# A change to a kernel

A Trainium2 kernel in raw Bass. Each change is traced through the code before it is run; then its result is given, and at the end why.

## The inputs

From the reference program:

~~~python
kernel_name = 'mk_macaron_d1_jaxref_r8_f149ac'
_drawn_inputs = setup_inputs
def setup_inputs(seed: int=0):
    np.random.seed(seed)
    _w = jnp.asarray
    def _L0_attn_setup():
        import jax, jax.numpy as jnp
        import numpy as np
        H = 512
        D = H // 4
        key = jax.random.key(seed)
        k1, k2, k3, k4, k5 = jax.random.split(key, 5)
        x = jax.random.normal(k1, (4, 512, H), dtype=jnp.float32)
        s_in = 1.0 / np.sqrt(H)
        Wqkv = jax.random.normal(k2, (H, 3 * D), dtype=jnp.float32) * s_in
        bqkv = jax.random.normal(k3, (3 * D,), dtype=jnp.float32) * 0.01
        Wo = jax.random.normal(k4, (D, H), dtype=jnp.float32) * (1.0 / np.sqrt(D))
        bo = jax.random.normal(k5, (H,), dtype=jnp.float32) * 0.01
        return {'x': x, 'Wqkv': Wqkv, 'bqkv': bqkv, 'Wo': Wo, 'bo': bo}
    _L0_attn_in = _L0_attn_setup()
    def _L0_ffn_setup():
        import jax, jax.numpy as jnp
        import numpy as np
        TOP_K = 2
        key = jax.random.key(seed)
        k0, k1, k2 = jax.random.split(key, 3)
        B, S, D, H, E = (4, 256, 512, 512, 8)
        sc = 1.0 / np.sqrt(D).astype(np.float32)
        x = jax.random.normal(k0, (B, S, D), dtype=jnp.float32)
        W_gate = jax.random.normal(k1, (D, E), dtype=jnp.float32) * sc
        b_gate = jnp.zeros((E,), dtype=jnp.float32)
        W_e = jax.random.normal(k2, (E, D, H), dtype=jnp.float32) * sc
        b_e = jnp.zeros((E, H), dtype=jnp.float32)
        return {'x': x, 'W_gate': W_gate, 'b_gate': b_gate, 'W_e': W_e, 'b_e': b_e}
    _L0_ffn_in = _L0_ffn_setup()
    _d = {'L0_attn_x': _L0_attn_in['x'], 'L0_attn_Wqkv': _L0_attn_in['Wqkv'], 'L0_attn_bqkv': _L0_attn_in['bqkv'], 'L0_attn_Wo': _L0_attn_in['Wo'], 'L0_attn_bo': _L0_attn_in['bo'], 'L0_ffn_W_gate': _L0_ffn_in['W_gate'], 'L0_ffn_b_gate': _L0_ffn_in['b_gate'], 'L0_ffn_W_e': _L0_ffn_in['W_e'], 'L0_ffn_b_e': _L0_ffn_in['b_e']}
    _x0 = _d['L0_attn_x']
    _d['L0_attn_x'] = jax.random.normal(jax.random.fold_in(jax.random.key(seed), 1), (4, 256, 512), dtype=_x0.dtype)
    del _x0
    return _d
def setup_inputs(seed=0):
    import zlib
    import numpy as np
    out = dict(_drawn_inputs(seed))
    spreads = {'L0_ffn_b_gate': (0.0, 0.1), 'L0_ffn_b_e': (0.0, 0.1)}
    factors = {'L0_attn_bqkv': 2.964, 'L0_attn_bo': 4.171}
    for name, (base, spread) in spreads.items():
        noise = np.random.default_rng([zlib.crc32(name.encode()), seed]).standard_normal(out[name].shape)
        drawn = base * np.exp(spread * noise) if base else spread * noise
        out[name] = jnp.asarray(drawn.astype(out[name].dtype))
    for name, factor in factors.items():
        out[name] = (out[name] * factor).astype(out[name].dtype)
    return out
~~~

## The kernel

This version passes the check below. Parts that the changes do not touch are left out, as marked.

~~~python
from contextlib import ExitStack
import concourse.bass as bass
from concourse import mybir
P = 128
ALU = mybir.AluOpType
ACT = mybir.ActivationFunctionType
F32 = mybir.dt.float32
F32R = mybir.dt.float32r
BF16 = mybir.dt.bfloat16
I32 = mybir.dt.int32
U32 = mybir.dt.uint32
AX_X = mybir.AxisListType.X
EPS = 1e-5
TOP_K = 2
def macaron_kernel(nc, x_in, w_qkv, b_qkv, w_o, b_o, w_gate, b_gate, w_e, b_e, out):
    B, S, H = x_in.shape
    E, _, HO = w_e.shape
    D = w_o.shape[0]
    T = B * S
    NT = T // P
    NC = H // P
    TB = S // P
    J = NT * TOP_K
    JB = TB * TOP_K
    NS = T * TOP_K // P + E - 1
    WE = NC * H
    SCALE = float(D) ** -0.5
    HALF_MEAN = 0.5 / TOP_K
    NO_PAIR = 2 * TOP_K * T
# ... lines 30 to 32 left out
    x_rows = x_in.rearrange("b s h -> (b s) h")
    out_rows = out.rearrange("b s h -> (b s) h")
    with ExitStack() as ctx:
        def sb(name, shape, dt=F32, at=ctx):
            return at.enter_context(nc.sbuf_tensor(name, shape, dt))
        def psum(name, shape):
            return ctx.enter_context(nc.psum_tensor(name, shape, F32))
        def sem(name):
            return ctx.enter_context(nc.semaphore(name))
        xn_dram = [nc.dram_tensor(f"xn_dram{f}", [T, H], F32, kind="Internal") for f in range(2)]
# ... lines 43 to 45 left out
        YB = 3
        ZB = 2
        MR = 8
        x = sb("x", [P, NT, H])
        whi = sb("whi", [P, E * WE], F32R)
        with ExitStack() as loading:
            raw = sb("raw", [P, E * WE], at=loading)
        wlo = sb("wlo", [P, E * WE], F32R)
        be_bc = sb("be_bc", [P, E * H])
        with ExitStack() as end:
            z_mid = sb("z_mid", [P, 2, TOP_K, H], at=end)
        wqkv = sb("wqkv", [P, NC, 3 * D])
        wo = sb("wo", [P, H])
        bo_bc = sb("bo_bc", [P, H])
# ... lines 60 to 62 left out
        bqk = sb("bqk", [P, 2])
        stats = sb("stats", [P, MR, 6])
# ... lines 65 to 70 stand in the diff
        top = sb("top", [P, TB, 8])
        topi = sb("topi", [P, TB, 8], U32)
        onehot = sb("onehot", [P, NT, TOP_K, E], BF16)
        ident = sb("ident", [P, P])
        before = sb("before", [P, P], BF16)
# ... lines 76 to 79 left out
        thresh = sb("thresh", [P, E, NT])
        part_id = sb("part_id", [P, 1])
        place_id = sb("place_id", [P, J])
# ... lines 83 to 85 left out
        excl = sb("excl", [P, E])
        rank_f = sb("rank_f", [P, J])
        rank_u = sb("rank_u", [P, J], U32)
        slot_r = sb("slot_r", [P, J], U32)
        rank_t = sb("rank_t", [P, J], U32)
        place_lo = sb("place_lo", [P, NS])
        place = sb("place", [P, NS], U32)
        tok = sb("tok", [P, NS], U32)
        eid_f = sb("eid_f", [1, NS])
        eid = sb("eid", [1, NS], I32)
        slot_tiles = sb("slot_tiles", [1, YB, -(-NS // YB)])
        used = sb("used", [1, YB, -(-NS // YB)])
        sent_all = sb("sent_all", [1, YB])
        sent_f = sb("sent_f", [1, YB])
        sent = sb("sent", [1, YB], I32)
# ... lines 101 to 104 left out
        with ExitStack() as shared:
            xn = sb("xn", [P, XN, H], at=shared)
# ... lines 107 to 113 stand in the diff
                passed = sb("passed", [1, NS, E], at=part)
                row_hot = sb("row_hot", [P, J, P], BF16, at=part)
                picked = sb("picked", [P, NT, TOP_K, E], at=part)
                start_t = sb("start_t", [P, J], at=part)
                slot_t = sb("slot_t", [P, J], at=part)
            with ExitStack() as part:
                xt_att = sb("xt_att", [P, NC, S], at=part)
                qk = sb("qk", [P, 2, S], at=part)
                v_ring = [sb(f"v{i}", [P, TB, D], at=part) for i in range(2)]
                prob = sb("prob", [P, TB, S], at=part)
                pt = sb("pt", [P, TB, S], at=part)
                ot = prob[:, 0, :]
                z_rows = sb("z_rows", [P, ZB, TOP_K, H], at=part)
        with ExitStack() as shared:
            xg = sb("xg", [P, XG, H], at=shared)
            xt_hi = sb("xt_hi", [P, 2, H], F32R, at=shared)
            xt_lo = sb("xt_lo", [P, 2, H], F32R, at=shared)
            ypre = sb("ypre", [P, 2, H], at=shared)
            yrow = sb("yrow", [P, YB, H], at=shared)
        with ExitStack() as shared:
            z_last = sb("z_last", [P, NT - 2 - ZB, TOP_K, H], at=shared)
# ... lines 135 to 139 left out
        y0_ps = psum("y0_ps", [P, 512])
        qk_ps = psum("qk_ps", [P, 512])
        v_ps = psum("v_ps", [P, 512])
        sp_ps = psum("sp_ps", [P, 512])
# ... lines 144 to 174 stand in the diff
        tp_copied = sem("tp_copied")
        gate_done = sem("gate_done")
# ... lines 177 to 195 left out
        scattered = [sem(f"scattered{s}") for s in range(YB)]
        z_in = [[sem(f"z_loaded{f}_{s}") for s in range((ZB, NT)[f])] for f in range(2)]
        z_first = [[sem(f"z_first{i}_{k}") for k in range(TOP_K)] for i in range(TB)]
# ... lines 199 to 220 left out
        for b in range(B):
            tp_uses += (of("att", b + 1) if b + 1 < B else []) + (of("g1", b - 1) if b else [])
            norms += (of("g1", b - 1) if b else []) + (of("att", b + 2) if b + 2 < B else [])
        norms += of("g1", B - 1)
        tp_uses += of("g1", B - 1) + [("exp1", t) for t in range(NS)]
        use_no = {u: n for n, u in enumerate(tp_uses)}
        norm_no = {u: n for n, u in enumerate(norms)}
        def xn_slot(n):
            return n if n < NT else n % XN
        def xn_at(n):
            s = xn_slot(n)
            return xn[:, s, :] if s < XN else xn_more[:, s - XN, :]
        def last_in_slot(n):
            return next((m for m in range(n - 1, -1, -1) if xn_slot(m) == xn_slot(n)), None)
# ... lines 235 to 273 stand in the diff
            sp.dma_start(bqk[:], b_qkv[0:2 * D].rearrange("(j d) -> d j", j=2),
                         allow_slow_non_contiguous=True).then_inc(att_in, 16)
            sp.dma_start(bv_bc[:], b_qkv[2 * D:3 * D].partition_broadcast(P)).then_inc(att_in, 16)
            sp.dma_start(bo_bc[:], b_o.partition_broadcast(P)).then_inc(att_in, 16)
            def wait_scatters(f):
                sp.wait_ge(sent_made, f + 1)
                counts = [sp.value_load(sent[0:1, s:s + 1], min_val=16 * (T * TOP_K // P // YB),
                                        max_val=16 * 2 * NS) for s in range(YB)]
                for s in range(YB):
                    sp.wait_ge(scattered[s], counts[s])
            def load_z(f, i):
                ring = (ZB, NT)[f]
                if f == 0 and i >= ZB:
                    sp.wait_ge(x_ffn, i - ZB + 1)
                if f and i == ZB + 2:
                    sp.wait_ge(tp_full, len(tp_uses))
                if f and i == ZB + 3:
                    sp.wait_ge(exp_done, 2 * NS)
                    sp.wait_ge(yrow_made, 2 * NS)
# ... lines 293 to 305 left out
            for i in range(NT):
                sp.wait_ge(x_ffn, NT + i + 1)
                sp.dma_start(out_rows[i * P:(i + 1) * P, :], x[:, i, :]).then_inc(out_stored, 16)
            for s in range(YB):
                sp.wait_ge(scattered[s], 16 * 2 * slot_uses(YB, s))
            sp.wait_ge(out_stored, 16 * NT)
        @block.gpsimd
        def _(pool):
            steps = [0]
            def link(ins):
                steps[0] += 1
                ins.then_inc(const_step, 1)
# ... lines 318 to 324 stand in the diff
            link(pool.memset(ones[:], 1.0))
            pool.affine_select(out=before[:], in_=ones[:], compare_op=ALU.is_gt, fill=0.0, base=0,
                               pattern=[[1, P]], channel_multiplier=-1).then_inc(const_made, 1)
            pool.memset(neg_half[:], -0.5).then_inc(const_made, 1)
            pool.iota(iota_e[:], pattern=[[1, E]], base=0, channel_multiplier=0,
                      allow_small_or_imprecise_dtypes=True).then_inc(const_made, 1)
            pool.iota(iota_r[:], pattern=[[1, P]], base=0, channel_multiplier=0,
# ... lines 332 to 339 stand in the diff
                      base=-NO_PAIR, channel_multiplier=0,
                      allow_small_or_imprecise_dtypes=True).then_inc(const_made, 1)
            pool.memset(zeros_e[:], 0.0).then_inc(const_made, 1)
            for s in range(YB):
                pool.memset(sent_all[:, s:s + 1], 16.0 * slot_uses(YB, s)).then_inc(const_made, 1)
            pool.iota(slot_tiles[:], pattern=[[1, YB], [YB, -(-NS // YB)]], base=0, channel_multiplier=0,
                      allow_small_or_imprecise_dtypes=True).then_inc(const_made, 1)
            pool.wait_ge(const_made, CONSTS)
            def deviations(kind, b):
                n = norm_no[(kind, TB * b)]
                s = n % MR
                pool.wait_ge(var_made, n // TB + 1)
                if n >= MR:
                    pool.wait_ge(xn_made, n - MR + TB)
                pool.tensor_tensor(rstd[:, s:s + TB], var_eps[:, s:s + TB], neg_half[:], ALU.pow
                                   ).then_inc(rstd_made, 1)
# ... lines 356 to 362 left out
            def scatter(f, t):
# ... lines 364 to 367 left out
                ).then_inc(scattered[t % YB], 16)
            def experts(f):
                pool.wait_ge(tok_made, f + 1)
                for s in range(NT):
                    pool.wait_ge(xn_stored[s], 16 * stores_from(s, len(norms) if f else NT))
# ... lines 373 to 385 left out
            def add_bo(b):
                for i in range(TB * b, TB * (b + 1)):
                    pool.wait_ge(xn_made, norm_no[("att", i)] + 1)
                    pool.tensor_tensor(x[:, i, :], x[:, i, :], bo_bc[:], ALU.add).then_inc(bo_added, 1)
            def attention_input(b):
                for i in range(TB * b, TB * (b + 1)):
                    sum_z(0, i)
# ... lines 393 to 400 stand in the diff
            attention_input(1)
            add_bo(0)
            add_bo(1)
            for b in range(B):
# ... lines 405 to 407 left out
                if b:
                    deviations("g1", b - 1)
# ... lines 410 to 412 left out
            deviations("g1", B - 1)
            experts(1)
            for i in SUM_END:
# ... lines 416 to 422 stand in the diff
                          allow_slow_non_contiguous=True).then_inc(gate_in, 16)
# ... lines 424 to 438 stand in the diff
                    act.activation(xt_gate[:, :, (i % TB) * P:(i % TB + 1) * P],
                                   tp_ps[n % 2][:].rearrange("p (c t) -> p c t", c=NC),
                                   ACT.Copy).then_inc(tp_copied, 1)
            def copy_logits(f, b):
# ... lines 443 to 446 left out
                act.activation(logit_t[:], gate_ps, ACT.Identity, bias=bg[:]).then_inc(gate_copied, 1)
            def copy_att(b):
                for i in range(TB * b, TB * (b + 1)):
# ... lines 450 to 453 left out
                    act.activation(xt_att[:, :, (i % TB) * P:(i % TB + 1) * P],
                                   tp_ps[n % 2][:].rearrange("p (c t) -> p c t", c=NC),
                                   ACT.Copy).then_inc(tp_copied, 1)
            def mark_partition(f):
                act.wait_ge(in_tile_made, f + 1)
                act.activation(mark[:, 0, :, :], in_tile[:], ACT.Identity, scale=part_id[:]
                               ).then_inc(mark_made, 1)
            def experts(f):
                n0 = use_no[(f"exp{f}", 0)]
                def hi_rows(t, full, done):
# ... lines 464 to 466 left out
                    act.activation(xt_hi[:, t % 2, :], tp_ps[(n0 + t) % 2][:], ACT.Copy
                                   ).then_inc(tp_copied, 1)
                def relu(t, made, sent):
                    act.wait_ge(ypre_made, made)
                    if sent is not None:
                        act.wait_ge(scattered[t % YB], sent)
                    act.activation(yrow[:, t % YB, :], ypre[:, t % 2, :], ACT.Relu,
                                   scale=HALF_MEAN).then_inc(yrow_made, 1)
                def sent(t):
                    return 16 * (f * slot_uses(YB, t % YB) + t // YB)
                def tile(t):
# ... lines 478 to 492 stand in the diff
                if b:
                    act.wait_ge(score_done, b)
                for j in range(2):
                    act.activation(qk[:, j, :], qk_ps[:, j * S:(j + 1) * S], ACT.Identity,
                                   bias=bqk[:, j:j + 1]).then_inc(qk_copied, 1)
            def softmax(b):
# ... lines 499 to 501 left out
                    act.wait_ge(x_att, TB * b)
                for q in range(TB):
# ... lines 504 to 526 stand in the diff
            copy_qk(0)
            for b in range(B):
                if b + 1 < B:
                    copy_att(b + 1)
                if b == 0:
                    for s in range(YB):
                        act.wait_ge(scattered[s], 16 * slot_uses(YB, s))
# ... lines 534 to 544 left out
                act.activation(ot, sp_ps[:, 0:S], ACT.Copy).then_inc(ot_copied, 1)
# ... lines 546 to 550 left out
            mark_partition(1)
            experts(1)
        @block.tensor
        def _(pe):
            def warm_up(n, bank=rk_ps):
# ... lines 556 to 566 stand in the diff
                    pe.wait_ge(xn_made, m + 1)
                    if n >= 2:
# ... lines 569 to 572 left out
                    for c in range(NC):
                        last = pe.transpose(tp_ps[n % 2][:, c * P:(c + 1) * P],
                                            xn_at(m)[:, c * P:(c + 1) * P], ident[:])
                    last.then_inc(tp_full, 1)
            exp_uses = {n: int(kind[-1]) * NS + t for n, (kind, t) in enumerate(tp_uses) if kind[:3] == "exp"}
# ... lines 578 to 606 left out
            def token_list(f):
                pe.wait_ge(mark_made, 2 * (f + 1))
                for j in range(J):
                    if j % JB == 0:
                        pe.wait_ge(row_hot_made, (f * J + j) // JB + 1)
# ... lines 612 to 614 left out
                warm_up(WARM[f])
            def experts(f):
# ... lines 617 to 624 left out
                def product(t, tile_no, copied, made, read):
                    e = pe.value_load(eid[0:1, bass.ds(tile_no, 1)], min_val=0, max_val=E - 1)
# ... lines 627 to 632 stand in the diff
                            pe.wait_ge(xt_made, made)
                        for c in range(NC):
                            last = pe.matmul(y_ps[t % 2][:], rows[:, t % 2, c * P:(c + 1) * P],
                                             w[:, bass.ds(e * WE + c * H, H)],
# ... lines 637 to 641 left out
                def tile(t):
# ... lines 643 to 645 left out
                        else:
                            transposes(t + 1, landed(t + 1), tp_copied, n0)
# ... lines 648 to 669 stand in the diff
                if b:
                    pe.wait_ge(qk_copied, 2 * b)
# ... lines 672 to 675 left out
                for j in range(2):
                    for c in range(NC):
                        last = pe.matmul(qk_ps[:, j * S:(j + 1) * S], wqkv[:, c, j * D:(j + 1) * D],
# ... lines 679 to 703 left out
            def mix_v(b):
                pe.wait_ge(pt_copied, b + 1)
                pe.wait_ge(v_made, b + 1)
                for k in range(TB):
                    last = pe.matmul(sp_ps[:, 0:S], v_ring[b % 2][:, k, :], pt[:, k, :],
                                     start=(k == 0), stop=(k == TB - 1))
                last.then_inc(ot_done, 1)
            def project_out(b):
# ... lines 712 to 715 left out
                for q in range(TB):
# ... lines 717 to 741 stand in the diff
            warm_up(WARM_ATT)
            pe.wait_ge(att_in, 16 * ATT_LOADS)
            transpose_xn("att", 0)
            warm_up(2)
# ... lines 746 to 777 left out
        def _(dve):
            steps = [0]
            def step(ins):
                steps[0] += 1
                ins.then_inc(dve_step, 1)
# ... lines 783 to 796 stand in the diff
                    read.append(step(dve.bn_stats(stats[:, s + i, :], x[:, TB * b + i, :])))
                for i in range(TB):
                    dve.wait_ge(dve_step, read[i])
                    last = step(dve.bn_aggr(mv[:, s + i, :], stats[:, s + i, :]))
                dve.wait_ge(dve_step, last)
                if n >= MR:
# ... lines 803 to 808 stand in the diff
                    s = n % MR
                    if last_in_slot(n) is not None:
                        dve.wait_ge(tp_full, use_no[norms[last_in_slot(n)]] + 1)
                        if stores_from(xn_slot(n), n):
                            dve.wait_ge(xn_stored[xn_slot(n)], 16 * stores_from(xn_slot(n), n))
                    dve.wait_ge(rstd_made, n // TB + 1)
                    dve.tensor_scalar(xn_at(n), x[:, i, :], mv[:, s, 0:1], rstd[:, s:s + 1],
                                      ALU.subtract, ALU.mult).then_inc(xn_made, 1)
            def choose(f, b):
                m = f * B + b
                dve.wait_ge(logit_done, m + 1)
                dve.tensor_reduce(logit[:], logit_ps[:, :, :, 0:E].rearrange("p t c e -> p t e c"), AX_X, ALU.add
                                  ).then_inc(logit_read, 1)
                dve.wait_ge(logit_read, m + 1)
                tops = [step(dve.max(top[:, i, :], logit[:, i, :])) for i in range(TB)]
                for i in range(TB):
                    dve.wait_ge(dve_step, tops[i])
                    last = step(dve.max_index(topi[:, i, :], top[:, i, :], logit[:, i, :]))
                dve.wait_ge(dve_step, last)
                dve.tensor_tensor(onehot[:, TB * b:TB * (b + 1), :, :],
                                  iota_e[:].unsqueeze(1).unsqueeze(1).broadcast_to([P, TB, TOP_K, E]),
                                  topi[:, :, 0:TOP_K].unsqueeze(3).broadcast_to([P, TB, TOP_K, E]),
                                  ALU.is_equal).then_inc(onehot_made, 1)
            def pair_columns(b):
                return slice(JB * b, JB * (b + 1))
            def pick_rank(f, b):
                tiles = slice(TB * b, TB * (b + 1))
                dve.wait_ge(rank_done, f * B + b + 1)
                dve.tensor_tensor(picked[:, tiles], onehot[:, tiles],
                                  rank[:, tiles, :].unsqueeze(2).broadcast_to([P, TB, TOP_K, E]),
                                  ALU.mult).then_inc(rank_read, 1)
# ... lines 840 to 851 left out
            def split_rank(f, b):
                pick_rank(f, b)
                dve.wait_ge(rank_read, f * (B + 1) + b + 1)
                link(sum_rank(b))
                link(rank_to_int(b))
                rank_row(b).then_inc(row_made, 1)
                step(rank_tile(b))
            def row_hots(f, b):
                dve.wait_ge(row_made, f * B + b + 1)
                dve.tensor_tensor(row_hot[:, pair_columns(b), :],
                                  iota_r[:].unsqueeze(1).broadcast_to([P, JB, P]),
                                  slot_r[:, pair_columns(b)].unsqueeze(2).broadcast_to([P, JB, P]),
                                  ALU.is_equal).then_inc(row_hot_made, 1)
            def tile_experts(f):
                link(dve.tensor_tensor(passed[:], iota_t[0:1, :].unsqueeze(2).broadcast_to([1, NS, E]),
                                       incl[0:1, :].unsqueeze(1).broadcast_to([1, NS, E]), ALU.is_ge))
                link(dve.tensor_reduce(eid_f[:], passed[:], AX_X, ALU.add))
                dve.tensor_scalar(eid[:], eid_f[:], float(E - 1), None, ALU.min).then_inc(eid_made, 1)
            def count_sent(f):
                link(dve.tensor_tensor(used[:], slot_tiles[:],
                                       incl[0:1, E - 1:E].unsqueeze(2).broadcast_to([1, YB, -(-NS // YB)]),
                                       ALU.is_lt))
                link(dve.tensor_reduce(sent_f[:], used[:], AX_X, ALU.add))
                if f == 0:
                    dve.tensor_scalar(sent[:], sent_f[:], 16.0, None, ALU.mult).then_inc(sent_made, 1)
# ... lines 877 to 883 stand in the diff
                dve.wait_ge(rank_read, (f + 1) * (B + 1))
                rank_step = step(sum_rank(B - 1))
                tile_step = step(dve.tensor_reduce(ntile[:], above[:], AX_X, ALU.add))
                dve.wait_ge(dve_step, rank_step)
                rank_step = step(rank_to_int(B - 1))
                dve.wait_ge(dve_step, tile_step)
                tile_step = step(dve.tensor_tensor_scan(incl[:], ntile[:], zeros_e[:], 0.0, ALU.add, ALU.add))
                dve.wait_ge(dve_step, rank_step)
                rank_row(B - 1).then_inc(row_made, 1)
                dve.wait_ge(dve_step, tile_step)
                tile_step = step(dve.tensor_tensor(excl[:], incl[:], ntile[:], ALU.subtract))
                rank_step = step(rank_tile(B - 1))
                dve.wait_ge(dve_step, tile_step)
                link(dve.tensor_tensor(picked[:], onehot[:], excl[:].unsqueeze(1).unsqueeze(1)
                                       .broadcast_to([P, NT, TOP_K, E]), ALU.mult))
                link(dve.tensor_reduce(start_t[:], picked[:].rearrange("p t k e -> p (t k) e"), AX_X, ALU.add))
                link(dve.tensor_tensor(slot_t[:], start_t[:], rank_t[:], ALU.add))
                dve.tensor_tensor(in_tile[:], iota_t[:].unsqueeze(1).broadcast_to([P, J, NS]),
                                  slot_t[:].unsqueeze(2).broadcast_to([P, J, NS]), ALU.is_equal
                                  ).then_inc(in_tile_made, 1)
                dve.wait_ge(in_tile_made, f + 1)
                dve.tensor_tensor(mark[:, 1, :, :], in_tile[:],
                                  place_id[:].unsqueeze(2).broadcast_to([P, J, NS]),
                                  ALU.mult).then_inc(mark_made, 1)
                row_hots(f, B - 1)
                if f == 0:
                    tile_experts(f)
                dve.wait_ge(list_done, f + 1)
                link(dve.tensor_scalar(place_lo[:], list_ps[:, 0, :], float(NO_PAIR), None, ALU.add))
                link(dve.tensor_tensor(place[:], list_ps[:, 1, :], place_lo[:], ALU.add))
# ... lines 914 to 922 stand in the diff
                    dve.wait_ge(tp_copied, copied)
                    dve.tensor_tensor(xt_lo[:, t % 2, :], tp_ps[(n0 + t) % 2][:],
                                      xt_hi[:, t % 2, :].bitcast(F32), ALU.subtract).then_inc(xt_made, 1)
                def bias(t, tile_no, done, used):
                    e = dve.value_load(eid[0:1, bass.ds(tile_no, 1)], min_val=0, max_val=E - 1)
                    dve.wait_ge(exp_done, done)
                    if used is not None:
# ... lines 930 to 949 stand in the diff
                    for k in range(TOP_K):
                        dve.wait_ge(z_first[i][k], 16)
                        done = dve.tensor_tensor(x[:, i, :], x[:, i, :], z_slot(0, i)[:, k, :], ALU.add)
                        if k + 1 < TOP_K:
                            link(done)
                    done.then_inc(x_ffn, 1)
                elif f == 0 or i in SUM_END:
                    dve.wait_ge(z_summed, NT - TB + SUM_END.index(i) + 1 if f else i - TB + 1)
                    dve.tensor_tensor(x[:, i, :], x[:, i, :], z_slot(f, i)[:, 0, :], ALU.add
                                      ).then_inc(x_ffn, 1)
                else:
                    dve.wait_ge(z_in[1][i], 16)
                    link(dve.tensor_tensor(x[:, i, :], x[:, i, :], z_slot(1, i)[:, 0, :], ALU.add))
# ... lines 963 to 968 left out
            def add_bv(b):
                dve.wait_ge(v_done, b + 1)
                if b >= 2:
                    dve.wait_ge(ot_done, b - 1)
# ... lines 973 to 1000 stand in the diff
            add_z_batch(1)
            moments("att", 1)
            normalise("att", 1)
            dve.wait_ge(att_in, 16 * ATT_LOADS)
            for s in range(YB):
                dve.wait_ge(scattered[s], 16 * slot_uses(YB, s))
            add_bv(0)
            for b in range(B):
# ... lines 1009 to 1011 left out
                link(dve.tensor_reduce(smax[:], sp_ps[:].rearrange("p (q k) -> p q k", q=TB), AX_X, ALU.max))
                dve.tensor_scalar(nmax[:], smax[:], -SCALE, None, ALU.mult).then_inc(nmax_made, 1)
# ... lines 1014 to 1033 left out
                for q in range(TB):
# ... lines 1035 to 1037 left out
                    dve.scalar_tensor_tensor(out=x[:, i, :], in0=y_ps[q][:], scalar=pinv[:, q:q + 1],
                                             in1=x[:, i, :], op0=ALU.mult, op1=ALU.add).then_inc(x_att, 1)
            dve.wait_ge(x_att, TB * B)
            moments("g1", B - 1)
            normalise("g1", B - 1)
            choose(1, B - 2)
            split_rank(1, B - 3)
            row_hots(1, B - 3)
# ... lines 1046 to 1052 stand in the diff
_INS = ['L0_attn_x', 'L0_attn_Wqkv', 'L0_attn_bqkv', 'L0_attn_Wo', 'L0_attn_bo',
        'L0_ffn_W_gate', 'L0_ffn_b_gate', 'L0_ffn_W_e', 'L0_ffn_b_e']
def kernel(**inputs):
# ... lines 1056 to 1061 left out
    for name in _INS:
        a = _np.ascontiguousarray(inputs[name])
        arrays[f"in_{name}_dram"] = a
        args.append(nc.dram_tensor(f"in_{name}_dram", a.shape, _mybir.dt.from_np(a.dtype),
                                   kind="ExternalInput").ap())
    out = nc.dram_tensor("out_0_dram", inputs['L0_attn_x'].shape, _mybir.dt.float32,
                         kind="ExternalOutput").ap()
# ... lines 1069 to 1071 left out
~~~

## The check

Each version is built for the chip and then run in the instruction-level simulator with its race detector on. The run must end, and the outputs must be finite and agree with the reference within bounds. A version can fail by a data race, a semaphore race, a deadlock, NaN or inf, wrong values, a read of memory that it has not written, or a refusal by the build. The simulator fills memory that was never written with NaN and refuses most reads of bytes that still belong to an earlier tile. The race detector takes semaphore waits and drains, with what follows from them, as order. Queue order serves between TensorE's matmuls and transposes, except in the row-tile case below; on another engine it does not order a compute instruction's write after an earlier compute instruction's read, whatever the distance. It also counts as data races, when nothing orders them, two engines on one PSUM bank and 32-partition quadrant, reads included; two matmuls from different row tiles of one tiling mode into one bank and quadrant; and two Pool instructions in which different Q7 cores both read or both write the same 16 partitions, the cores being counted from each operand's start partition. A wait on an engine's compute instruction covers its earlier compute instructions. Most reads of SBUF or PSUM bytes last written under another tensor's name are refused, padding included.

## Change 1, to the kernel above

~~~diff
--- before.py
+++ after.py
@@ -65,6 +65,7 @@
         mv = sb("mv", [P, MR, 2])
         var_eps = sb("var_eps", [P, MR])
         rstd = sb("rstd", [P, MR])
+        off = sb("off", [P, MR])
         neg_half = sb("neg_half", [P, TB])
         logit_t = sb("logit_t", [P, S])
         logit = sb("logit", [P, TB, E])
@@ -107,7 +108,6 @@
             xt_gate = sb("xt_gate", [P, NC, S], at=shared)
             with ExitStack() as part:
                 xn_more = sb("xn_more", [P, NT - XN, H], at=part)
-                ones_row = sb("ones_row", [1, P], at=part)
                 in_tile = sb("in_tile", [P, J, NS], at=part)
                 mark = sb("mark", [P, 2, J, NS], BF16, at=part)
                 above = sb("above", [P, E, NT], at=part)
@@ -144,31 +144,27 @@
         g_ps = psum("g_ps", [P, 512])
         rk_ps = psum("rk_ps", [P, 512])
         y_ps = [y0_ps, qk_ps]
-        be_ps = [y0_ps, qk_ps, v_ps, sp_ps]
         gate_ps = g_ps[:, 0:S]
         logit_ps = g_ps[:, S:S + TB * P].rearrange("p (t c q) -> p t c q", t=TB, c=NC)
         rank = rk_ps[:, 0:(NT + 1) * E].rearrange("p (t e) -> p t e", e=E)
         list_ps = g_ps[:, 0:2 * NS].rearrange("p (a t) -> p a t", a=2)
-        PE_CONSTS = 3
+        PE_CONSTS = 2
         CONSTS = 12 + YB
         ATT_LOADS = 5
-        x_in_sem = [sem(f"x_loaded{b}") for b in range(B)]
+        x_in_sem = [sem(f"x_loaded{i}") for i in range(NT)]
         gate_in = sem("gate_weights_loaded")
         gate_zeroed = sem("gate_zeroed")
-        be_in = sem("be_loaded")
+        be_in = [sem(f"be_loaded{n}") for n in range(2)]
         raw_in = [sem(f"raw_loaded{n}") for n in range(2 * E)]
         att_in = sem("attention_weights_loaded")
         const_made = sem("const_made")
         const_step = sem("const_step")
-        be_done = sem("be_done")
-        be_copied = sem("be_copied")
-        be_copied_act = sem("be_copied_act")
         hi_made = sem("hi_made")
-        lo_made_dve = sem("lo_made_dve")
-        lo_made_pool = sem("lo_made_pool")
+        lo_made = sem("lo_made")
         dve_step = sem("dve_step")
         var_made = sem("var_made")
         rstd_made = sem("rstd_made")
+        off_made = sem("off_made")
         xn_made = sem("xn_made")
         xn_stored = [sem(f"xn_stored{s}") for s in range(NT)]
         tp_full = sem("tp_full")
@@ -235,39 +231,47 @@
         def stores_from(s, upto):
             return sum(1 for n in range(upto) if xn_slot(n) == s and norms[n][0] != "att")
         SUM_END = [3, 5, 7]
-        MARK_AT = 13
-        WARM = [14, 10]
-        WARM_SPLIT = 6
+        WARM = [10, 10]
         WARM_ATT = 14
-        AHEAD = 5
-        DVE_HALVES = [1, 3, 5, 7, 12, 13, 14, 15]
-        POOL_HALVES = [n for n in range(2 * E) if n not in DVE_HALVES]
-        BE_ACT = [E - 2, E - 1]
+        HI_AHEAD = 11
+        LO_AHEAD = 5
+        LO_IN_TILE = [2, 2, 2, 2, 1, 1, 1]
+        assert LO_AHEAD + sum(LO_IN_TILE) == 2 * E
         def half(w, n):
             return w[:, n * (WE // 2):(n + 1) * (WE // 2)]
         def split_lo(eng, n, done):
             eng.wait_ge(hi_made, n + 1)
             eng.tensor_tensor(half(wlo, n), half(raw, n), half(whi, n).bitcast(F32),
                               ALU.subtract).then_inc(done, 1)
-        HEAD, STEP = 2, 6
-        LOOPS = (NS - 1 - HEAD) // STEP
-        REST = HEAD + LOOPS * STEP
+        HEADS, STEP = (E, 2), 6
+        LOOPS = [(NS - 1 - h) // STEP for h in HEADS]
+        REST = [h + n * STEP for h, n in zip(HEADS, LOOPS)]
         def slot_uses(ring, s):
             return sum(1 for t in range(NS) if t % ring == s)
         block = ctx.enter_context(nc.Block())
         @block.sync
         def _(sp):
-            for b in range(B):
-                sp.dma_start(x[:, TB * b:TB * (b + 1), :],
-                             x_rows[b * S:(b + 1) * S, :].rearrange("(t p) h -> p t h", p=P)
-                             ).then_inc(x_in_sem[b], 16)
-            for n in range(2 * E):
-                if n >= AHEAD:
-                    sp.wait_ge(hi_made, n - AHEAD + 1)
+            def load_half(n):
                 rows = w_e[n // 2].rearrange("(c p) h -> p c h", p=P)
                 sp.dma_start(half(raw, n).rearrange("p (c h) -> p c h", h=H),
                              rows[:, NC // 2 * (n % 2):NC // 2 * (n % 2 + 1), :]
                              ).then_inc(raw_in[n], 16)
+            def load_be(n):
+                part = slice(n * E // 2, (n + 1) * E // 2)
+                sp.dma_start(be_bc[:, n * E * H // 2:(n + 1) * E * H // 2],
+                             b_e[part, :].rearrange("e h -> (e h)").partition_broadcast(P)
+                             ).then_inc(be_in[n], 16)
+            for i in range(NT):
+                sp.dma_start(x[:, i, :], x_rows[i * P:(i + 1) * P, :]).then_inc(x_in_sem[i], 16)
+            for n in range(E):
+                load_half(n)
+            for i in range(NT):
+                sp.wait_ge(xn_made, i + 1)
+                sp.dma_start(xn_dram[0][i * P:(i + 1) * P, :], xn_at(i)).then_inc(xn_stored[i], 16)
+            load_be(0)
+            for n in range(E, 2 * E):
+                load_half(n)
+            load_be(1)
             sp.wait_ge(gathered[XG - 1], 16)
             sp.dma_start(wqkv[:], w_qkv.rearrange("(c p) n -> p c n", p=P)).then_inc(att_in, 16)
             sp.dma_start(wo[:], w_o).then_inc(att_in, 16)
@@ -318,7 +322,6 @@
                 pool.wait_ge(const_step, steps[0])
             pool.memset(wg[:], 0.0).then_inc(gate_zeroed, 1)
             pool.memset(bg[:], 0.0).then_inc(gate_zeroed, 1)
-            pool.memset(ones_row[:], 1.0).then_inc(const_made, 1)
             link(pool.memset(ident[:], 0.0))
             pool.affine_select(out=ident[:], in_=ident[:], compare_op=ALU.not_equal, fill=1.0, base=0,
                                pattern=[[-1, P]], channel_multiplier=1).then_inc(const_made, 1)
@@ -332,8 +335,9 @@
                       allow_small_or_imprecise_dtypes=True).then_inc(const_made, 1)
             pool.iota(iota_t[:], pattern=[[1, NS]], base=0, channel_multiplier=0,
                       allow_small_or_imprecise_dtypes=True).then_inc(const_made, 1)
-            pool.iota(thresh[:], pattern=[[0, E], [P, NT]], base=0, channel_multiplier=0,
-                      allow_small_or_imprecise_dtypes=True).then_inc(const_made, 1)
+            link(pool.iota(thresh[:], pattern=[[0, E], [P, NT]], base=0, channel_multiplier=0,
+                           allow_small_or_imprecise_dtypes=True))
+            pool.memset(thresh[:, :, 0:1], -1.0).then_inc(const_made, 1)
             pool.iota(part_id[:], pattern=[[0, 1]], base=0, channel_multiplier=1,
                       allow_small_or_imprecise_dtypes=True).then_inc(const_made, 1)
             pool.iota(place_id[:].rearrange("p (t k) -> p t k", k=TOP_K), pattern=[[P, NT], [T, TOP_K]],
@@ -393,8 +397,6 @@
                 deviations("att", b)
             for b in range(B):
                 deviations("g0", b)
-            for n in POOL_HALVES:
-                split_lo(pool, n, lo_made_pool)
             experts(0)
             pool.wait_ge(att_in, 16 * ATT_LOADS)
             deviations("att", 0)
@@ -416,7 +418,6 @@
                 sum_z(1, i)
         @block.scalar
         def _(act):
-            act.dma_start(be_bc[0:1, :], b_e.rearrange("(a e) h -> a (e h)", a=1)).then_inc(be_in, 16)
             act.wait_ge(gate_zeroed, 2)
             act.dma_start(wg[:, :, 0:E], w_gate.rearrange("(c p) e -> p c e", p=P)).then_inc(gate_in, 16)
             act.dma_start(bg[0:E, :], b_gate.rearrange("(e a) -> e a", a=1),
@@ -424,15 +425,20 @@
             def split_hi(n):
                 act.wait_ge(raw_in[n], 16)
                 act.activation(half(whi, n), half(raw, n), ACT.Copy).then_inc(hi_made, 1)
-            def store_xn(f, i):
-                m = norm_no[(f"g{f}", i)]
+            def store_xn(i):
+                m = norm_no[("g1", i)]
                 act.wait_ge(xn_made, m + 1)
-                act.dma_start(xn_dram[f][i * P:(i + 1) * P, :], xn_at(m)
+                act.dma_start(xn_dram[1][i * P:(i + 1) * P, :], xn_at(m)
                               ).then_inc(xn_stored[xn_slot(m)], 16)
+            def normalise(i):
+                act.wait_ge(off_made, i // TB + 1)
+                act.activation(xn_at(i), x[:, i, :], ACT.Identity, bias=off[:, i:i + 1],
+                               scale=rstd[:, i:i + 1]).then_inc(xn_made, 1)
             def copy_gate(f, b):
                 for i in range(TB * b, TB * (b + 1)):
                     n = use_no[(f"g{f}", i)]
-                    store_xn(f, i)
+                    if f:
+                        store_xn(i)
                     if f * B + b:
                         act.wait_ge(gate_done, f * B + b)
                     act.wait_ge(tp_full, n + 1)
@@ -478,15 +484,19 @@
                     if t + 1 < NS:
                         hi_rows(t + 1, n0 + t + 2, f * NS + t or None)
                     relu(t, f * NS + t + 1, sent(t) or None)
+                head, first = HEADS[f], 0 if f == 0 else 1
+                hi_left = list(range(HI_AHEAD, 2 * E)) if f == 0 else []
                 hi_rows(0, n0 + 1, None)
-                for t in range(HEAD + STEP):
+                for t in range(head + first * STEP):
                     tile(t)
-                with act.Fori(1, LOOPS) as r:
+                    if hi_left:
+                        split_hi(hi_left.pop(0))
+                with act.Fori(first, LOOPS[f]) as r:
                     for j in range(STEP):
-                        t = HEAD + j
+                        t = head + j
                         hi_rows(t + 1, r * STEP + (n0 + t + 2), r * STEP + (f * NS + t))
                         relu(t, r * STEP + (f * NS + t + 1), r * (16 * STEP // YB) + sent(t))
-                for t in range(REST, NS):
+                for t in range(REST[f], NS):
                     tile(t)
             def copy_qk(b):
                 act.wait_ge(qk_done, b + 1)
@@ -504,23 +514,24 @@
                     act.activation(prob[:, q, :], sp_ps[:, q * S:(q + 1) * S], ACT.Exp,
                                    bias=nmax[:, q:q + 1], scale=SCALE,
                                    accum_out=psumrow[:, q:q + 1]).then_inc(prob_made, 1)
+            his = list(range(HI_AHEAD))
+            for i in range(TB):
+                normalise(i)
             act.wait_ge(gate_in, 32)
             for b in range(B):
+                for i in range(TB * (b + 1), min(TB * (b + 2), NT)):
+                    normalise(i)
                 if b:
                     copy_logits(0, b - 1)
                 copy_gate(0, b)
-                for n in range(2 * b + 2 if b else 0, 2 * b + 4):
-                    split_hi(n)
+                if b:
+                    split_hi(his.pop(0))
             copy_logits(0, B - 1)
-            for n in range(2 * B + 2, MARK_AT):
+            while len(his) > 3:
+                split_hi(his.pop(0))
+            mark_partition(0)
+            for n in his:
                 split_hi(n)
-            mark_partition(0)
-            for n in range(MARK_AT, 2 * E):
-                split_hi(n)
-            for e in BE_ACT:
-                act.wait_ge(be_done, e + 1)
-                act.activation(be_bc[:, e * H:(e + 1) * H], be_ps[e % len(be_ps)][:], ACT.Copy
-                               ).then_inc(be_copied_act, 1)
             experts(0)
             act.wait_ge(att_in, 16 * ATT_LOADS)
             copy_att(0)
@@ -556,11 +567,6 @@
                 for _ in range(n):
                     pe.matmul(bank[:], ones[:], ones[:].unsqueeze(1).broadcast_to([P, 4, P]),
                               start=True, stop=True)
-            def broadcast_be(e):
-                if e >= len(be_ps):
-                    pe.wait_ge(be_copied, e - len(be_ps) + 1)
-                pe.matmul(be_ps[e % len(be_ps)][:], ones_row[:], be_bc[0:1, e * H:(e + 1) * H],
-                          start=True, stop=True).then_inc(be_done, 1)
             def transpose_xn(kind, b):
                 for i in range(TB * b, TB * (b + 1)):
                     n, m = use_no[(kind, i)], norm_no[(kind, i)]
@@ -627,6 +633,9 @@
                     pe.wait_ge(tp_copied, copied)
                     if read is not None:
                         pe.wait_ge(ypre_made, read)
+                    if f == 0 and t < E:
+                        pe.wait_ge(hi_made, 2 * (t + 1))
+                        pe.wait_ge(lo_made, 2 * (t + 1))
                     n = 0
                     for rows, w in ((xt_hi, whi), (xt_hi, wlo), (xt_lo, whi)):
                         if rows is xt_lo:
@@ -648,22 +657,16 @@
                     product(t, t, n0 + t + 1, f * NS + t + 1, f * NS + t - 1 if f or t >= 2 else None)
                 transposes(0, landed(0), tp_copied, n0 - 1)
                 pe.wait_ge(eid_made, f + 1)
-                if f == 0:
-                    warm_up(WARM_SPLIT)
-                    pe.wait_ge(lo_made_dve, len(DVE_HALVES))
-                    pe.wait_ge(lo_made_pool, len(POOL_HALVES))
-                    pe.wait_ge(be_copied, E - len(BE_ACT))
-                    pe.wait_ge(be_copied_act, len(BE_ACT))
-                for t in range(HEAD):
+                for t in range(HEADS[f]):
                     tile(t)
-                with pe.Fori(0, LOOPS) as r:
+                with pe.Fori(0, LOOPS[f]) as r:
                     for j in range(STEP):
-                        t = HEAD + j
+                        t = HEADS[f] + j
                         transposes(t + 1, r * (16 * STEP // XG) + landed(t + 1), xt_made,
                                    r * STEP + (f * NS + t))
                         product(t, r * STEP + t, r * STEP + (n0 + t + 1), r * STEP + (f * NS + t + 1),
                                 r * STEP + (f * NS + t - 1))
-                for t in range(REST, NS):
+                for t in range(REST[f], NS):
                     tile(t)
             def project_qk(b):
                 pe.wait_ge(tp_copied, use_no[("att", TB * (b + 1) - 1)] + 1)
@@ -717,25 +720,22 @@
                     pe.matmul(y_ps[q][:], ot[:, q * P:(q + 1) * P], wo[:], start=True, stop=True
                               ).then_inc(wo_done, 1)
             pe.wait_ge(const_made, PE_CONSTS)
-            warm_up(6)
-            pe.wait_ge(be_in, 16)
-            biases = list(range(E))
-            for _ in range(2):
-                broadcast_be(biases.pop(0))
+            warm_up(12)
             for b in range(B):
                 transpose_xn("g0", b)
                 if b:
                     transpose_logits(0, b - 1)
-                broadcast_be(biases.pop(0))
-                if b == 0:
+                else:
+                    warm_up(3)
                     pe.wait_ge(gate_in, 32)
                 gate(0, b)
+                warm_up(2, sp_ps)
                 if b:
                     count(0, b - 1)
-            broadcast_be(biases.pop(0))
             transpose_logits(0, B - 1)
+            warm_up(4, sp_ps)
             count(0, B - 1)
-            broadcast_be(biases.pop(0))
+            warm_up(12, sp_ps)
             token_list(0)
             experts(0)
             pe.wait_ge(z_first[0][0], 16)
@@ -783,14 +783,13 @@
                 return steps[0]
             def link(ins):
                 dve.wait_ge(dve_step, step(ins))
-            def copy_be(e):
-                dve.wait_ge(be_done, e + 1)
-                dve.tensor_copy(be_bc[:, e * H:(e + 1) * H], be_ps[e % len(be_ps)][:]).then_inc(be_copied, 1)
             def moments(kind, b):
                 n = norm_no[(kind, TB * b)]
                 s = n % MR
                 read = []
                 for i in range(TB):
+                    if kind == "g0":
+                        dve.wait_ge(x_in_sem[TB * b + i], 16)
                     if (kind, b) == ("att", 0):
                         add_z(0, i)
                         dve.wait_ge(x_ffn, i + 1)
@@ -803,6 +802,12 @@
                     dve.wait_ge(rstd_made, (n - MR) // TB + 1)
                 dve.tensor_scalar(var_eps[:, s:s + TB], mv[:, s:s + TB, 1], EPS, None,
                                   ALU.add).then_inc(var_made, 1)
+            def offsets(b):
+                s = TB * b
+                dve.wait_ge(rstd_made, b + 1)
+                dve.scalar_tensor_tensor(out=off[:, s:s + TB], in0=mv[:, s:s + TB, 0], scalar=-1.0,
+                                         in1=rstd[:, s:s + TB], op0=ALU.mult, op1=ALU.mult
+                                         ).then_inc(off_made, 1)
             def normalise(kind, b):
                 for i in range(TB * b, TB * (b + 1)):
                     n = norm_no[(kind, i)]
@@ -877,7 +882,7 @@
                 else:
                     link(dve.tensor_scalar(sent_f[:], sent_f[:], 16.0, None, ALU.mult))
                     dve.tensor_tensor(sent[:], sent_f[:], sent_all[:], ALU.add).then_inc(sent_made, 1)
-            def route(f, halves_left):
+            def route(f):
                 pick_rank(f, B - 1)
                 dve.tensor_tensor(above[:], rank[:, NT, :].unsqueeze(2).broadcast_to([P, E, NT]),
                                   thresh[:], ALU.is_gt).then_inc(rank_read, 1)
@@ -914,9 +919,8 @@
                 dve.tensor_single_scalar(tok[:], place[:], T - 1, ALU.bitwise_and).then_inc(tok_made, 1)
                 if f:
                     tile_experts(f)
-                for n in halves_left:
-                    split_lo(dve, n, lo_made_dve)
-                count_sent(f)
+                if f:
+                    count_sent(f)
             def experts(f):
                 n0 = use_no[(f"exp{f}", 0)]
                 def lo_rows(t, copied):
@@ -930,20 +934,29 @@
                         dve.wait_ge(yrow_made, used)
                     dve.tensor_tensor(ypre[:, t % 2, :], y_ps[t % 2][:],
                                       be_bc[:, bass.ds(e * H, H)], ALU.add).then_inc(ypre_made, 1)
+                halves = list(range(LO_AHEAD, 2 * E)) if f == 0 else []
                 def tile(t):
                     if t + 1 < NS:
                         lo_rows(t + 1, n0 + t + 2)
+                    if f == 0 and t < len(LO_IN_TILE):
+                        for _ in range(LO_IN_TILE[t]):
+                            split_lo(dve, halves.pop(0), lo_made)
                     bias(t, t, f * NS + t + 1, f * NS + t - 1 if f or t >= 2 else None)
                 dve.wait_ge(eid_made, f + 1)
                 lo_rows(0, n0 + 1)
-                for t in range(HEAD):
+                if f == 0:
+                    for n in range(2):
+                        dve.wait_ge(be_in[n], 16)
+                for t in range(HEADS[f]):
                     tile(t)
-                with dve.Fori(0, LOOPS) as r:
+                    if f == 0 and t == len(LO_IN_TILE):
+                        count_sent(f)
+                with dve.Fori(0, LOOPS[f]) as r:
                     for j in range(STEP):
-                        t = HEAD + j
+                        t = HEADS[f] + j
                         lo_rows(t + 1, r * STEP + (n0 + t + 2))
                         bias(t, r * STEP + t, r * STEP + (f * NS + t + 1), r * STEP + (f * NS + t - 1))
-                for t in range(REST, NS):
+                for t in range(REST[f], NS):
                     tile(t)
             def add_z(f, i):
                 if f == 0 and i < TB:
@@ -973,28 +986,27 @@
                 dve.tensor_tensor(v_ring[b % 2][:], v_ps[:, 0:TB * D].rearrange("p (t d) -> p t d", t=TB),
                                   bv_bc[:].unsqueeze(1).broadcast_to([P, TB, D]), ALU.add
                                   ).then_inc(v_made, 1)
-            biases = [e for e in range(E) if e not in BE_ACT]
             for b in range(B):
-                dve.wait_ge(x_in_sem[b], 16)
                 moments("g0", b)
                 if b:
-                    normalise("g0", b - 1)
-            normalise("g0", B - 1)
-            for _ in range(2):
-                copy_be(biases.pop(0))
+                    offsets(b - 1)
+            offsets(B - 1)
             dve.wait_ge(const_made, CONSTS)
-            todo = list(DVE_HALVES)
-            split_lo(dve, todo.pop(0), lo_made_dve)
-            for b in range(B):
-                copy_be(biases.pop(0))
-                if b:
-                    split_rank(0, b - 1)
-                choose(0, b)
-                if b + 1 < B:
-                    split_lo(dve, todo.pop(0), lo_made_dve)
-                if b:
-                    row_hots(0, b - 1)
-            route(0, todo)
+            choose(0, 0)
+            split_lo(dve, 0, lo_made)
+            choose(0, 1)
+            split_rank(0, 0)
+            row_hots(0, 0)
+            split_lo(dve, 1, lo_made)
+            choose(0, 2)
+            split_rank(0, 1)
+            row_hots(0, 1)
+            choose(0, 3)
+            split_rank(0, 2)
+            row_hots(0, 2)
+            route(0)
+            for n in range(2, LO_AHEAD):
+                split_lo(dve, n, lo_made)
             experts(0)
             moments("att", 0)
             normalise("att", 0)
@@ -1046,7 +1058,7 @@
             split_rank(1, B - 2)
             row_hots(1, B - 2)
             choose(1, B - 1)
-            route(1, [])
+            route(1)
             experts(1)
             for i in range(NT):
                 add_z(1, i)
~~~

### Trace

1. The diff, hunk by hunk.
- SBUF: adds `off` [P, MR]; removes `ones_row`.
- Constants and semaphores: removes `be_ps`. `PE_CONSTS` goes 3 to 2, while `CONSTS = 12 + YB` stands as context. `x_in_sem` becomes per tile and `be_in` a list of two. `be_done`, `be_copied` and `be_copied_act` go, the `lo_made_*` pair merges into `lo_made`, and `off_made` is new.
- Schedule numbers: `HEADS=(E, 2)`, `LOOPS` and `REST` become lists; `HI_AHEAD=11`, `LO_AHEAD=5`, `LO_IN_TILE`.
- SP: x by tile, all 16 raw halves without a throttle, first-pass `xn_dram[0]` stores, and `be_bc` by two broadcast DMAs.
- Pool: the `ones_row` memset is removed; `thresh` column 0 is set to -1 after a linked iota; the lo halves are removed.
- ACT: g0 normalisation by `activation` with `off` and `rstd`; hi halves partly inside `experts(0)`.
- PE: the bias broadcast is removed, per-tile `hi_made`/`lo_made` waits are added, warm-ups change.
- DVE: `offsets`, a new prologue order, lo halves inside tiles, `count_sent(0)` after tile 7.

2. Sizes: B=4, S=256, H=512, E=8, T=1024, NT=8, TB=2, J=16, NS=16+7=23, WE=2048, YB=3. `LOOPS` = [(22-8)//6, (22-2)//6] = [2, 3], and `REST` = [20, 20]. For f=0, tiles 0..7, then 8..13 and 14..19, then 20..22: all 23 tiles once. For f=1, tiles 0..1, three trips to 19, then 20..22. ACT with f=1 runs 2+6=8 tiles, then r=1, 2. The counts agree on PE, ACT and DVE.

3. `off`: does ACT read `rstd` and `off` after they are written? `offsets(b)` waits `rstd_made >= b+1`, reads `mv` and `rstd`, writes `off[:, 2b:2b+2]` and increments `off_made`. ACT waits `off_made >= i // TB + 1`. Tile 0 needs 1 and tile 7 needs 4. The Pool write of `rstd` reaches ACT through DVE's wait. The operands are SBUF [P, 1] scale and bias, which the Trainium skill's ScalarE page allows as per-partition operands. The ordering is sound provided Pool reaches `deviations`.

4. Weights: can product t meet an unsplit expert? The memset of `thresh[:, :, 0:1]` to -1 makes every count pass the first threshold, so `ntile >= 1` for each expert and `eid[t] <= t`. PE waits for 2(t+1) halves of each kind for t<8, which covers experts 0..t. Later tiles have all 16. The link between iota and memset waits `const_step`, so the write over a write is ordered. With at least one tile per expert, the tile total is at most 8 + floor(2047/128) = 23, which fits NS.

5. Does a circle exist over `hi_made`? Before `experts(0)`, ACT splits 0..10: one each after b=1, 2, 3, then 3..7, `mark_partition(0)`, then 8..10. Tiles 0..4 split 11..15. Product 5 needs 12, and half 11 follows relu 0. Product 7 needs 16, and half 15 follows relu 4. No circle. For lo, five precede `experts(0)`. Tile 0 splits two before bias 0, giving 7, while product 0 needs 2. Product 3 needs 8 and product 7 needs 16; after tiles 0..6 the total is 5+11=16. No circle here.

6. `count_sent(0)` runs at `t == 7`, inside `range(HEADS[0])` = 0..7, so `sent_made` does reach 1. `incl` is not rewritten until `route(1)`. Closed.

7. Constants: the removed line `pool.memset(ones_row[:], 1.0).then_inc(const_made, 1)` carried an increment. Who still waits for it? PE waits `PE_CONSTS`; Pool has `pool.wait_ge(const_made, CONSTS)`; DVE has `dve.wait_ge(const_made, CONSTS)`.
Increments in the old Pool stream, every line of which up to the wait is printed or in the diff: `ones_row` 1, `ident` 2, `before` 3, `neg_half` 4, `iota_e` 5, `iota_r` 6, `iota_t` 7, `thresh` 8, `part_id` 9, `place_id` 10, `zeros_e` 11, three `sent_all` 14, `slot_tiles` 15. `CONSTS = 12 + 3 = 15`: exact.

8. The new stream: `ident` 1, `before` 2, `neg_half` 3, `iota_e` 4, `iota_r` 5, `iota_t` 6, `thresh` 7, `part_id` 8, `place_id` 9, `zeros_e` 10, `sent_all` 13, `slot_tiles` 14. Does the `thresh` pair give one more? The iota goes through `link`, which increments `const_step`, and only the memset increments `const_made`. So it still counts one. `ones` also goes through `link`. The total is 14.

9. Could another engine supply the fifteenth? The old count is already exactly 15 from Pool alone, and no added line increments `const_made`. An extra unseen increment would have made 15 no proof that the constants were complete in the passing version. So Pool's wait for 15 is never met.

10. Following it: Pool stops before every `deviations` and `experts`. `rstd_made` stays 0. DVE finishes `moments("g0", 0)` and `moments("g0", 1)`, then `offsets(0)` waits `rstd_made >= 1` for ever. ACT's first `normalise(0)` waits `off_made >= 1`; PE's first transpose waits `xn_made >= 1`. SP issues x and eight raw halves, then waits `xn_made >= 1`. All five streams stand still.

11. Can anything fail before that? x tiles each have their own semaphore and DVE waits each one. The raw halves are disjoint and each has its own `raw_in`. PE's `PE_CONSTS=2` covers `ident` and `before`, and `ones` was linked ahead of `before`, so `warm_up(12)` into `rk_ps` reads written bytes, with no other engine on that bank. `bn_stats` writes distinct rows. ACT's gate loads wait `gate_zeroed >= 2`.

12. Build side: `off` adds 32 bytes per partition. The SBUF total cannot be formed, as several sizes are left out. Immediate -1.0 on VectorE and a step-1 broadcast DMA raise no rule. Lines left out might use removed names such as `HEAD`; nothing printed does.

13. Weighing: the rework of halves, loops and tile counts holds together. The certain fault is the count: 14 increments against a wait of 15 on Pool, on every schedule, at the end of its constants and before any later work. The run is forecast to hang there, with DVE's own wait for `CONSTS` never even reached.

Verdict before the run: it deadlocks (chance of passing: 3 in 100).

### Result

The version deadlocked.

~~~text
DeadlockException: Deadlock detected!
simulate(): machine quiescent with 41 timeline(s) still parked — deadlock:
  core 0 I-1206: parked on SemWait { wait: SyncWait { sync_type: semaphore, id: 137, ant_name: Some("xn_made"), wait_mode: sem_ge_imm, wait_value: Some(1), wait_reg: None }, receive_overhead_ns: 29 }
  core 0 I-236: parked on SemWait { wait: SyncWait { sync_type: semaphore, id: 129, ant_name: Some("const_made"), wait_mode: sem_ge_imm, wait_value: Some(15), wait_reg: None }, receive_overhead_ns: 8 }
  core 0 I-3678: parked on SemWait { wait: SyncWait { sync_type: semaphore, id: 135, ant_name: Some("rstd_made"), wait_mode: sem_ge_imm, wait_value: Some(1), wait_reg: None }, receive_overhead_ns: 7 }
[cut]
~~~

## Trying a fix

Steps 7 to 9 found it. I-236, parked on `const_made` at 15, is Pool's `CONSTS` wait, against 14 increments; `rstd_made` at 1 is DVE's in `offsets(0)`, `xn_made` at 1 PE's or SP's. The message is cut. `CONSTS` must become `11 + YB`.

~~~diff
--- before.py
+++ after.py
@@ -150,5 +150,5 @@
         list_ps = g_ps[:, 0:2 * NS].rearrange("p (a t) -> p a t", a=2)
         PE_CONSTS = 2
-        CONSTS = 12 + YB
+        CONSTS = 11 + YB
         ATT_LOADS = 5
         x_in_sem = [sem(f"x_loaded{i}") for i in range(NT)]
~~~

With YB = 3 the wait becomes 14, exactly what Pool's stream supplies, so it still covers `slot_tiles`, the last constant. PE's count of 2 already fits. The new risk is what the hang hid: `choose(0, 1)` now precedes `split_rank(0, 0)`, so `count` needs its own wait on `rank_read`, likely present since the second pass uses that order. The half splits and loop counts were recounted and close without a circle. Chance of passing: 77 in 100.

The patched version failed with a data race.

~~~text
RaceCondition: Single-core race (core 0)
WRITE(row_hot) without proper synchronization with prior op READ(pt) which is PE instruction #707, but this WRITE is only synchronized with PE instructions through #701.
Prior Instruction I-2779 :  PE Matmult out=[dt.float32@sp_ps_set:[[512, 128], [1, 256]]] in=[dt.float32@pt_set+256:[[512, 128], [1, 256]], dt.float32@v1_set+128:[[256, 128], [1, 128]]] start_tensor_calc=False stop_tensor_calc=True tile_size=(128, 128) tile_position=(0, 0)  update:S[ot_done]++1
Current Instruction I-4501 : DVE TensorTensor wait:S[row_made]>=5 out=[dt.bfloat16@row_hot_set:[[2048, 128], [1, 512]]] in=[dt.bfloat16@iota_r_set:[[128, 128], [0, 4], [1, 128]], dt.uint32@slot_r_set:[[16, 128], [1, 4], [0, 128]]] op=AluOpType.is_equal  update:S[row_hot_made]++1
~~~

### A second try, on top of the first

The first try's cause held: the hang is gone and a second fault shows. The message sets DVE's second-pass write of `row_hot`, `row_made` at 5 for batch 0, against a PE read of `pt+256`. The two share bytes. `pt` begins 4096+2048+2048+2048 = 10240 bytes into its part and ends at 12288. `row_hot` follows `xn_more`, likely 4 x 2048 (XN stands in a left-out line), then `in_tile`, `mark`, `above` and `passed`, 3936 bytes: 12128. With `ones_row`, 512 bytes more, it began at 12640, clear of `pt`. Removing that declaration set the fault off. `row_hot` needs at least 160 bytes. Restoring the declaration alone restores every offset in the part; a wait on `ot_done` in `row_hots` could close a circle inside the attention loop.

~~~diff
--- before.py
+++ after.py
@@ -109,4 +109,5 @@
             with ExitStack() as part:
                 xn_more = sb("xn_more", [P, NT - XN, H], at=part)
+                ones_row = sb("ones_row", [1, P], at=part)
                 in_tile = sb("in_tile", [P, J, NS], at=part)
                 mark = sb("mark", [P, 2, J, NS], BF16, at=part)
~~~

The part regains the layout of the passing version, apart from the 32-byte shift that `off` gives both parts alike, so `row_hot` begins after `pt`. No instruction touches `ones_row`, and no count changes. The part fitted with it before. The run had already reached the second pass's routing, so the reworked first pass seems cleared. What remains is `route(1)` and `experts(1)`, little changed; an ordering that the removed first-pass waits once supplied could still be missing there. Chance of passing: 88 in 100.

The patched version passed the check.

The pass confirms that 14 is the right count for `CONSTS` and that the `ones_row` declaration clears the reported race; the patched version was not run on a chip. It cures both faults: `row_hot` no longer shares bytes with `pt`, and no wait is added. It gives up one line of the change and its 512 bytes in that part. The try guessed at `XN`, a left-out value, and marked it likely.

## Why change 1 failed

Two rules decide the case. The first comes from the code: a wait for 15 on a semaphore that gets 14 increments never ends. Before the change the `ones_row` memset gave the fifteenth. With `CONSTS = 11 + YB` the wait is for all of Pool's increments, so it still covers every constant. The code's count would hang a chip as well (not run), a cause the Trainium skill's page on debugging hangs lists as an unsatisfiable semaphore wait.

The second concerns two parts laid over the same bytes: a write through one name must be ordered after the reads through the other, and by the message the write is ordered after PE's instructions only through #701, while the matmul that reads `pt` is #707. What protected the first batch of `row_hot` before was no wait but its place, likely past the end of `pt`. The 512 bytes of `ones_row` gave it that place, so in the patched version the declaration has a use although no instruction touches it any more.

The trace in hindsight. The forecast of a deadlock was right. Steps 7 to 10 decided it: 15 increments before, 14 after, a wait for 15, then the chain through `rstd_made`, `off_made` and `xn_made`. The waits on `off_made` are not in the printed part of the message; DVE's own wait for `CONSTS` is, as step 13 says, not reached. Step 9's "no added line increments `const_made`" is false as worded: the added memset of `thresh` does, in place of the iota. Step 8 counts it, so the total of 14 stands.

The trace did not see the second fault. Step 1 lists the removal of `ones_row`, and step 12 weighs only the space total, not where the tensors declared after it in the part come to lie. The hang hid this: the first try's run went on into the second pass before the race showed.

Step 2 holds: "ACT with f=1 runs 2+6=8 tiles, then r=1, 2" agrees with `act.Fori(1, 3)`, and the tiles sum to 23. Step 12 rested on left-out lines for the space total and for removed names; the program was built and simulated, which settles both for the build. Most of what steps 3 to 6 concern lies after the hang. The patched version runs through it and passes, which agrees with their orderings and counts.

To carry over. When a change removes an instruction that increments a counting semaphore, recount the increments left against every constant that waits on it: here `PE_CONSTS` was lowered and `CONSTS` was not. When it adds, removes or resizes a tensor in a part that shares its bytes with another, recompute the offsets of all that follows it, even if the tensor is no longer used, and check that every new overlap is ordered by waits.
